# Completion semaphores for loading the first-half expert sums in the final expert stage

A Trainium2 kernel in raw Bass, reviewed for correctness before it was run.

## The reference

~~~python
import numpy as np
import jax
import jax.numpy as jnp
def _softmax(x, axis=-1):
    return jax.nn.softmax(x, axis=axis)
def _gelu(x):
    return jax.nn.gelu(x, approximate=True)
def _silu(x):
    return jax.nn.silu(x)
def _sigmoid(x):
    return jax.nn.sigmoid(x)
def _layernorm(x, axis=-1, eps=1e-05):
    m = jnp.mean(x, axis=axis, keepdims=True)
    v = jnp.var(x, axis=axis, keepdims=True)
    return (x - m) / jnp.sqrt(v + eps)
def _scatter_add(tgt, idx, src, axis=0):
    return tgt.at[idx].add(src)
def _segment_sum(src, seg, n):
    return jax.ops.segment_sum(src, seg, n)
kernel_name = 'mk_audio_tower_d1_tok_audfeat512_r4_d92cd5'
def setup_inputs(seed: int=0):
    np.random.seed(seed)
    _w = jnp.asarray
    def _rec_inputs():
        import jax
        import jax.numpy as jnp
        _rk = jax.random.key(seed)
        x = -0.000392918 + 0.999932 * jax.random.normal(jax.random.fold_in(_rk, 1), (16, 750, 128), jnp.float32)
        return x
    x = _rec_inputs()
    def _L0_tok_setup():
        import jax, jax.numpy as jnp
        import numpy as np
        B, T, C = (8, 1024, 128)
        D = 512
        FACTOR = 2
        TEMP = 1e-05
        key = jax.random.key(seed)
        k = jax.random.split(key, 7)
        s = lambda fan: 1.0 / np.sqrt(fan)
        return {'features': jax.random.normal(k[0], (B, T, C), jnp.float32), 'W1': jax.random.normal(k[1], (C, D), jnp.float32) * s(C), 'b1': jnp.zeros((D,), jnp.float32), 'W2': jax.random.normal(k[2], (D, D), jnp.float32) * s(D), 'b2': jnp.zeros((D,), jnp.float32), 'W3': jax.random.normal(k[3], (D, 1), jnp.float32) * s(D), 'b3': jnp.zeros((1,), jnp.float32), 'factor': FACTOR}
    _L0_tok_all = _L0_tok_setup()
    _L0_tok_in = {k: v for k, v in _L0_tok_all.items() if k in ('W1', 'b1', 'W2', 'b2', 'W3', 'b3')}
    del _L0_tok_all
    def _L0_attn_setup():
        import jax, jax.numpy as jnp
        import numpy as np
        import math
        DIM = 128
        HEADS = 8
        DIM_HEAD = 64
        INNER = HEADS * DIM_HEAD
        B = 2
        N = 512
        def _alibi_slopes(heads):
            def pow2(n):
                start = 2 ** (-2 ** (-(math.log2(n) - 3)))
                return [start * start ** i for i in range(n)]
            if math.log2(heads).is_integer():
                return pow2(heads)
            cp2 = 2 ** math.floor(math.log2(heads))
            return pow2(cp2) + pow2(2 * cp2)[0::2][:heads - cp2]
        def _proj(xp, w1, wd):
            y = jnp.einsum('ed,bdn->ben', w1, xp)
            y = wd[None, :, 0:1] * y[..., :-2] + wd[None, :, 1:2] * y[..., 1:-1] + wd[None, :, 2:3] * y[..., 2:]
            return y
        def _split_heads(y, b, n):
            return y.reshape(b, HEADS, DIM_HEAD, n).transpose(0, 1, 3, 2)
        key = jax.random.key(seed)
        ks = jax.random.split(key, 9)
        s = 0.02
        return {'x': jax.random.normal(ks[0], (B, N, DIM), dtype=jnp.float32), 'gamma': jnp.ones((DIM,), jnp.float32), 'beta': jnp.zeros((DIM,), jnp.float32), 'wq1': jax.random.normal(ks[1], (INNER, DIM), jnp.float32) * s, 'wqd': jax.random.normal(ks[2], (INNER, 3), jnp.float32) * s, 'wk1': jax.random.normal(ks[3], (INNER, DIM), jnp.float32) * s, 'wkd': jax.random.normal(ks[4], (INNER, 3), jnp.float32) * s, 'wv1': jax.random.normal(ks[5], (INNER, DIM), jnp.float32) * s, 'wvd': jax.random.normal(ks[6], (INNER, 3), jnp.float32) * s, 'wout': jax.random.normal(ks[7], (DIM, INNER), jnp.float32) * s}
    _L0_attn_all = _L0_attn_setup()
    _L0_attn_in = {k: v for k, v in _L0_attn_all.items() if k in ('gamma', 'beta', 'wq1', 'wqd', 'wk1', 'wkd', 'wv1', 'wvd', 'wout')}
    del _L0_attn_all
    def _L0_ffn_setup():
        import jax, jax.numpy as jnp
        import numpy as np
        D, H, E, B, S = (128, 512, 16, 8, 2048)
        MAX_GROUP_SIZE = 1024
        MIN_CAPACITY = 8
        CAPACITY_FACTOR = 1.0
        def _group_dims(num_tokens, num_experts):
            num_groups = -(-num_tokens // MAX_GROUP_SIZE)
            while num_tokens % num_groups != 0 or num_groups % num_experts != 0:
                num_groups += 1
            return (num_tokens // num_groups, num_groups)
        key = jax.random.key(seed)
        ks = jax.random.split(key, 6)
        s = 0.02
        return {'x': jax.random.normal(ks[0], (B, S, D), jnp.float32), 'gate_w': jax.random.normal(ks[1], (D, E), jnp.float32) * s, 'w1': jax.random.normal(ks[2], (E, D, H), jnp.float32) * s, 'b1': jnp.zeros((E, H), jnp.float32), 'w2': jax.random.normal(ks[3], (E, H, D), jnp.float32) * s, 'b2': jnp.zeros((E, D), jnp.float32), 'sw1': jax.random.normal(ks[4], (D, H), jnp.float32) * s, 'sb1': jnp.zeros((H,), jnp.float32), 'sw2': jax.random.normal(ks[5], (H, D), jnp.float32) * s, 'sb2': jnp.zeros((D,), jnp.float32)}
    _L0_ffn_all = _L0_ffn_setup()
    _L0_ffn_in = {k: v for k, v in _L0_ffn_all.items() if k in ('gate_w', 'w1', 'b1', 'w2', 'b2', 'sw1', 'sb1', 'sw2', 'sb2')}
    del _L0_ffn_all
    return {'x': x, 'L0_tok_W1': _L0_tok_in['W1'], 'L0_tok_b1': _L0_tok_in['b1'], 'L0_tok_W2': _L0_tok_in['W2'], 'L0_tok_b2': _L0_tok_in['b2'], 'L0_tok_W3': _L0_tok_in['W3'], 'L0_tok_b3': _L0_tok_in['b3'], 'L0_attn_gamma': _L0_attn_in['gamma'], 'L0_attn_beta': _L0_attn_in['beta'], 'L0_attn_wq1': _L0_attn_in['wq1'], 'L0_attn_wqd': _L0_attn_in['wqd'], 'L0_attn_wk1': _L0_attn_in['wk1'], 'L0_attn_wkd': _L0_attn_in['wkd'], 'L0_attn_wv1': _L0_attn_in['wv1'], 'L0_attn_wvd': _L0_attn_in['wvd'], 'L0_attn_wout': _L0_attn_in['wout'], 'L0_ffn_gate_w': _L0_ffn_in['gate_w'], 'L0_ffn_w1': _L0_ffn_in['w1'], 'L0_ffn_b1': _L0_ffn_in['b1'], 'L0_ffn_w2': _L0_ffn_in['w2'], 'L0_ffn_b2': _L0_ffn_in['b2'], 'L0_ffn_sw1': _L0_ffn_in['sw1'], 'L0_ffn_sb1': _L0_ffn_in['sb1'], 'L0_ffn_sw2': _L0_ffn_in['sw2'], 'L0_ffn_sb2': _L0_ffn_in['sb2']}
def reference(x, L0_tok_W1, L0_tok_b1, L0_tok_W2, L0_tok_b2, L0_tok_W3, L0_tok_b3, L0_attn_gamma, L0_attn_beta, L0_attn_wq1, L0_attn_wqd, L0_attn_wk1, L0_attn_wkd, L0_attn_wv1, L0_attn_wvd, L0_attn_wout, L0_ffn_gate_w, L0_ffn_w1, L0_ffn_b1, L0_ffn_w2, L0_ffn_b2, L0_ffn_sw1, L0_ffn_sb1, L0_ffn_sw2, L0_ffn_sb2):
    import jax
    import jax.numpy as jnp
    def _L0_tok_ref(features, W1, b1, W2, b2, W3, b3, factor):
        import jax, jax.numpy as jnp
        import numpy as np
        B, T, C = (8, 1024, 128)
        D = 512
        FACTOR = 2
        TEMP = 1e-05
        Bv, Tv, Cv = features.shape
        Tnew = Tv // factor
        h = jax.nn.gelu(features @ W1 + b1, approximate=False)
        h = jax.nn.gelu(h @ W2 + b2, approximate=False)
        imp = jax.nn.sigmoid((h @ W3 + b3)[..., 0]) + TEMP
        imp = imp / imp.sum(axis=1, keepdims=True) * (Tv / factor)
        cs = jnp.cumsum(imp, axis=1)
        grid = jnp.arange(Tnew, dtype=cs.dtype)
        pc = jnp.maximum(cs[:, :, None] - grid[None, None, :], 0.0)
        Pp = jnp.pad(pc, ((0, 0), (1, 0), (0, 1)))
        Wt = Pp[:, 1:, :-1] - Pp[:, 1:, 1:] - (Pp[:, :-1, :-1] - Pp[:, :-1, 1:])
        Xnew = jnp.einsum('btn,btc->bnc', Wt, features)
        return Xnew
    def _L0_attn_ref(x, gamma, beta, wq1, wqd, wk1, wkd, wv1, wvd, wout):
        import jax, jax.numpy as jnp
        import numpy as np
        import math
        DIM = 128
        HEADS = 8
        DIM_HEAD = 64
        INNER = HEADS * DIM_HEAD
        B = 2
        N = 512
        def _alibi_slopes(heads):
            def pow2(n):
                start = 2 ** (-2 ** (-(math.log2(n) - 3)))
                return [start * start ** i for i in range(n)]
            if math.log2(heads).is_integer():
                return pow2(heads)
            cp2 = 2 ** math.floor(math.log2(heads))
            return pow2(cp2) + pow2(2 * cp2)[0::2][:heads - cp2]
        def _proj(xp, w1, wd):
            y = jnp.einsum('ed,bdn->ben', w1, xp)
            y = wd[None, :, 0:1] * y[..., :-2] + wd[None, :, 1:2] * y[..., 1:-1] + wd[None, :, 2:3] * y[..., 2:]
            return y
        def _split_heads(y, b, n):
            return y.reshape(b, HEADS, DIM_HEAD, n).transpose(0, 1, 3, 2)
        b, n, d = x.shape
        scale = DIM_HEAD ** (-0.5)
        mu = jnp.mean(x, axis=-1, keepdims=True)
        var = jnp.var(x, axis=-1, keepdims=True)
        xn = (x - mu) / jnp.sqrt(var + 1e-05) * gamma + beta
        xp = jnp.pad(xn.transpose(0, 2, 1), ((0, 0), (0, 0), (2, 0)))
        q = _split_heads(_proj(xp, wq1, wqd), b, n) * scale
        k = _split_heads(_proj(xp, wk1, wkd), b, n)
        v = _split_heads(_proj(xp, wv1, wvd), b, n)
        sim = jnp.einsum('bhid,bhjd->bhij', q, k)
        slopes = jnp.asarray(_alibi_slopes(HEADS), dtype=sim.dtype)
        idx = jnp.arange(n)
        bias = -jnp.abs(idx[None, :] - idx[:, None]).astype(sim.dtype)
        sim = sim + bias[None, None] * slopes[None, :, None, None]
        causal = jnp.triu(jnp.ones((n, n), bool), 1)
        sim = jnp.where(causal[None, None], -jnp.finfo(sim.dtype).max, sim)
        attn = jax.nn.softmax(sim, axis=-1)
        out = jnp.einsum('bhij,bhjd->bhid', attn, v)
        out = out.transpose(0, 2, 1, 3).reshape(b, n, INNER)
        return out @ wout.T
    def _L0_ffn_ref(x, gate_w, w1, b1, w2, b2, sw1, sb1, sw2, sb2):
        import jax, jax.numpy as jnp
        import numpy as np
        D, H, E, B, S = (128, 512, 16, 8, 2048)
        MAX_GROUP_SIZE = 1024
        MIN_CAPACITY = 8
        CAPACITY_FACTOR = 1.0
        def _group_dims(num_tokens, num_experts):
            num_groups = -(-num_tokens // MAX_GROUP_SIZE)
            while num_tokens % num_groups != 0 or num_groups % num_experts != 0:
                num_groups += 1
            return (num_tokens // num_groups, num_groups)
        Bn, Sn, Dn = x.shape
        En = gate_w.shape[1]
        T = Bn * Sn
        group_size, num_groups = _group_dims(T, En)
        cap = max(int(round(CAPACITY_FACTOR * group_size * num_groups / En)), MIN_CAPACITY)
        xg = x.reshape(num_groups, group_size, Dn)
        logits = jnp.einsum('gsd,de->gse', xg, gate_w)
        probs = jax.nn.softmax(logits, axis=-1)
        flat_probs = probs.transpose(2, 0, 1).reshape(En, T)
        scores, tok_idx = jax.lax.top_k(flat_probs, cap)
        xf = x.reshape(T, Dn)
        toks = xf[tok_idx]
        h = jax.nn.gelu(jnp.einsum('ecd,edh->ech', toks, w1) + b1[:, None, :])
        y = jnp.einsum('ech,ehd->ecd', h, w2) + b2[:, None, :]
        y = y * scores[..., None]
        routed = jnp.zeros_like(xf).at[tok_idx.reshape(-1)].add(y.reshape(-1, Dn))
        shared = jax.nn.gelu(xf @ sw1 + sb1) @ sw2 + sb2
        out = (routed + shared).reshape(Bn, Sn, Dn)
        return out
    h = _L0_tok_ref(x, L0_tok_W1, L0_tok_b1, L0_tok_W2, L0_tok_b2, L0_tok_W3, L0_tok_b3, 2)
    h = h + _L0_attn_ref(_layernorm(h, axis=-1), L0_attn_gamma, L0_attn_beta, L0_attn_wq1, L0_attn_wqd, L0_attn_wk1, L0_attn_wkd, L0_attn_wv1, L0_attn_wvd, L0_attn_wout)
    h = h + _L0_ffn_ref(_layernorm(h, axis=-1), L0_ffn_gate_w, L0_ffn_w1, L0_ffn_b1, L0_ffn_w2, L0_ffn_b2, L0_ffn_sw1, L0_ffn_sb1, L0_ffn_sw2, L0_ffn_sb2)
    return h
_drawn_inputs = setup_inputs
def setup_inputs(seed=0):
    import zlib
    import numpy as np
    out = dict(_drawn_inputs(seed))
    spreads = {'L0_tok_b1': (0.0, 0.1),
     'L0_tok_b2': (0.0, 0.1),
     'L0_attn_gamma': (1.0, 0.6),
     'L0_attn_beta': (0.0, 0.8),
     'L0_ffn_b1': (0.0, 0.8),
     'L0_ffn_b2': (0.0, 0.555),
     'L0_ffn_sb1': (0.0, 0.624),
     'L0_ffn_sb2': (0.0, 0.1)}
    factors = {'L0_attn_wq1': 8.0,
     'L0_attn_wqd': 8.0,
     'L0_attn_wk1': 8.0,
     'L0_attn_wkd': 8.0,
     'L0_attn_wv1': 8.0,
     'L0_attn_wvd': 8.0,
     'L0_attn_wout': 8.0,
     'L0_ffn_gate_w': 3.493,
     'L0_ffn_w1': 7.403,
     'L0_ffn_w2': 6.708}
    for name, (base, spread) in spreads.items():
        noise = np.random.default_rng([zlib.crc32(name.encode()), seed]).standard_normal(out[name].shape)
        drawn = base * np.exp(spread * noise) if base else spread * noise
        out[name] = jnp.asarray(drawn.astype(out[name].dtype))
    for name, factor in factors.items():
        out[name] = (out[name] * factor).astype(out[name].dtype)
    return out
~~~

## The kernel before

This version failed with a semaphore race:

~~~text
SemaphoreRace: PE (I-16626) waits for semaphore $200 s_first_half_sums_loaded >= 32, which can be met by SP (I-15346) (incremented it to 16), SP (I-15347) (incremented it to 32) and also by SP (I-15350) (incremented it to 80), SP (I-15351) (incremented it to 96): on hardware the wait may pass after either.
~~~

Parts that the change does not touch are left out, as marked.

~~~python
import concourse.bass as bass
from concourse import mybir
from contextlib import ExitStack
F32 = mybir.dt.float32
F32R = mybir.dt.float32r
I32 = mybir.dt.int32
U32 = mybir.dt.uint32
BF16 = mybir.dt.bfloat16
ALU = mybir.AluOpType
ACT = mybir.ActivationFunctionType
AX_X = mybir.AxisListType.X
B, T, C = 16, 750, 128
N = T // 2
PT_ = 125
TT_, NT = T // PT_, N // PT_
D = 512
DC = D // 128
HEADS, DH = 8, 64
E = 16
TOK = B * N
CAP = TOK // E
NE = N + 1
ROW = C + E
GE = E // 2
TEMP, EPS = 1e-5, 1e-5
MASKED = 3.4028234663852886e38
BITS = 30
# ... lines 28 to 41 left out
def build(nc, x, tW1, tb1, tW2, tb2, tW3, tb3, gamma, beta, wq1, wqd, wk1, wkd, wv1, wvd, wout,
          gate_w, ew1, eb1, ew2, eb2, sw1, sb1, sw2, sb2, out):
    ctx = ExitStack()
    with ctx:
        ctx.enter_context(nc.allow_non_contiguous_dma(reason="short vectors, once"))
        def sb(name, shape, dt=F32):
            return ctx.enter_context(nc.sbuf_tensor(name, shape, dt))
        mid = ctx.enter_context(ExitStack())
        def sbm(name, shape, dt=F32):
            return mid.enter_context(nc.sbuf_tensor(name, shape, dt))
        def sem(name):
            return ctx.enter_context(nc.semaphore(name))
        z_dram = nc.dram_tensor("z_scratch", (2 * B, N), F32, kind="Internal").ap()
        table = nc.dram_tensor("token_table", (TOK, ROW), F32, kind="Internal").ap()
        routed = nc.dram_tensor("routed", (TOK, C), F32, kind="Internal").ap()
        routed_b = routed.rearrange("(b n) c -> b n c", n=N)
        table_b = table.rearrange("(b n) c -> b n c", n=N)
        bank = [ctx.enter_context(nc.psum_tensor(f"bank{i}", [128, 512], F32)) for i in range(8)]
# ... lines 60 to 77 left out
        WQKT = sbm("WQKT", [128, 2, 2, D], F32R)
        WVT = sbm("WVT", [128, 2, D], F32R)
        WOT = sbm("WOT", [128, DC, 128])
# ... lines 81 to 85 left out
        XPAD = N + 2
        XE = XPAD + 1
        LN = 7
        READY = 2
        HEAD = 4
        HB = 1
# ... lines 92 to 123 left out
        PASSES = ((0, 0), (0, 1), (1, 0))
# ... lines 125 to 225 left out
        with ExitStack() as one:
            def sb_(name, shape, dt=F32):
                return one.enter_context(nc.sbuf_tensor(name, shape, dt))
            def sem(name):
                return one.enter_context(nc.semaphore(name))
# ... lines 231 to 238 left out
            X = sb_("X", [PT_, 2, TT_, C])
# ... lines 240 to 280 left out
            W_AT = (7, 8, 11, 12)
            block = one.enter_context(nc.Block())
            TOK_W, OTHER_W = 3, 14
# ... lines 284 to 617 left out
        with ExitStack() as two:
            def sb_(name, shape, dt=F32):
                return two.enter_context(nc.sbuf_tensor(name, shape, dt))
            def sem(name):
                return two.enter_context(nc.semaphore(name))
            FIRST, LAST = -1, B + 1
            SEG = (N, N + PT_, 0)
            PW = 2 * N + 3
            TW = N + PT_
# ... lines 627 to 632 left out
            VT = sb_("VT", [128, N])
            QK = sb_("QK", [128, 2, DC, N])
            V = sb_("V", [PT_, 2, NT, D])
            P = sb_("P", [PT_, 4, PW])
# ... lines 637 to 640 left out
            PT = sb_("PT", [128, 2, 4, TW])
            OT = sb_("OT", [128, DC, N])
# ... lines 643 to 736 left out
            PARTS = ((2,), (1, 0))
            ORDER = ((2, 0), (2, 1)), ((1, 0), (0, 0), (1, 1), (0, 1))
# ... lines 739 to 1078 left out
                                                               op0=ALU.mult, op1=ALU.add).then_inc(s_t1, 1)
                                dve.wait_ge(s_t1, n + 1)
                                wait(dve, s_sp, 8 * (m - 1) + 2 * d + 2)
                                nc.vector.scalar_tensor_tensor(out=QK[:, q, d], in0=ps[:, 2:N + 2],
                                                               scalar=qkd[:, q, d, 2:3], in1=tap1[:, q],
                                                               op0=ALU.mult, op1=ALU.add).then_inc(s_qk, 1)
                        if h == 0 and valid(b - 2):
                            m = b - 2
                            dve.wait_ge(s_le, m + 1)
                            nc.vector.reduce_sum(lsum[:], lg[:], AX_X).then_inc(s_lf, 1)
                            dve.wait_ge(s_lf, 3 * m + 1)
                            nc.vector.reciprocal(lrec[:], lsum[:]).then_inc(s_lf, 1)
                            dve.wait_ge(s_lf, 3 * m + 2)
                            nc.vector.tensor_tensor(row[:, :, C:ROW], lg[:],
                                                    lrec[:, :, None].broadcast_to([PT_, NT, E]),
                                                    ALU.mult).then_inc(s_lf, 1)
                        if (b, h) == (B + 1, 3):
                            j = 0
                            dve.wait_ge(s_sy, j + 1)
                            dve.wait_ge(s_hb, j + 1)
                            nc.vector.tensor_tensor(Hall[:, j], Hall[:, j], bS[j][:PT_, :NT * C].rearrange(
                                "p (t c) -> p t c", c=C), ALU.add)
                        if h == 1 and ahead(b + 1):
                            split_n2T(dve, b + 1)
                        if h >= 2 and weights_ahead(b + 3):
                            cell_overlap(dve, b + 3, h - 2)
                        if (b, h) == (0, 1):
                            cumulate(dve, B - HEAD, s_sig, s_zsum, 1)
                        if (b, h) == (0, 3):
                            cumulate(dve, B - HEAD, s_sig, s_zsum, 2)
                        if h == 1 and ahead(b + 2):
                            take_pooled(dve, b + 2, G2)
                        if (b, h) == (0, 6):
                            copy_cs(dve, HEAD, B - HEAD, G2, s_cp)
                            dve.wait_ge(s_csT, 2)
                        if h == 2 and ahead(b + 2):
                            pooled_stats(dve, b + 2)
                        if h == 2 and valid(b - 2):
                            m = b - 2
                            dve.wait_ge(s_pp, m + 1)
                            wait(dve, s_ps, 32 * m)
                            nc.vector.tensor_copy(pTs[:], G2[:E, :N]).then_inc(s_pc, 1)
                        if h == 1 and weights_ahead(b + 3):
                            take_cs(dve, b + 3)
                        if h == 3 and valid(b - 1):
                            m, base = b - 1, LN * (b - 1)
                            dve.wait_ge(s_wo, m + 1)
                            wait(dve, s_gp, 4 * m)
                            nc.vector.tensor_tensor(Hall[:, m], Hall[:, m],
                                                    G2[:PT_, :NT * C].rearrange("p (t c) -> p t c", c=C),
                                                    ALU.add).then_inc(s_g, 1)
                        if h == 4 and valid(b - 1):
                            m, base = b - 1, LN * (b - 1)
                            wait_apart(dve, s_g, base + 1, s_on[0])
                            ln_stats(lambda t: Hall[:, m, t], gstat, gmv, s_g, base + 1)
                        if h == 7 and valid(b - 1):
                            m = b - 1
                            dve.wait_ge(s_lp, m + 1)
                            nc.vector.reduce_max(lmax[:], G2[:PT_, :NT * E].rearrange("p (t e) -> p t e", e=E),
                                                 AX_X).then_inc(s_lm, 1)
                            dve.wait_ge(s_lm, 2 * m + 1)
                            nc.vector.tensor_tensor(lg[:], G2[:PT_, :NT * E].rearrange("p (t e) -> p t e", e=E),
                                                    lmax[:, :, None].broadcast_to([PT_, NT, E]),
                                                    ALU.subtract).then_inc(s_lm, 1)
                bodies(dve, body)
        mid.close()
        EW1 = sb("EW1", [128, 2, D])
        EW2 = sb("EW2", [128, 2, DC, C])
        EB1 = sb("EB1", [128, 2, DC])
        EB2 = sb("EB2", [PT_, 2, C])
        with ExitStack() as three:
            def sb_(name, shape, dt=F32):
                return three.enter_context(nc.sbuf_tensor(name, shape, dt))
            def sem(name):
                return three.enter_context(nc.semaphore(name))
            STEPS = BITS // 2
            NSUB = 5
            SLOT = PT_ // NSUB
            NA = CAP // SLOT
            AW = 16
            COLS = NT * B * GE
            ROUND = 1.5 * 2.0 ** 23
            RING = GE
            COUNTS, TOTALS, SELECTED = 3 * STEPS, STEPS, 9
            THRESHOLD = 4 * STEPS - 1
            LIST_MM = 6
            HOT = 3 + NA + SLOT
            LISTED = HOT + 3
            PASSED = NT + 1
            NB = B - HB
            UNITS = 4 * (NB + 1)
            FIRST_UNITS = 2
            STEP_UNITS = ([FIRST_UNITS + 2 * (k + 1) for k in range(STEPS)],
                          [43, 45, 46, 46, 46, 48, 48, 48, 50, 50, 50, 52, 52, 52, 54])
            LIST_UNITS = (33, 39, 41)
            AHEAD = 3
            GATHERS = (3, 3, 3, 3, 3, 0, 2, 16, 2, 2, 2)
            H_SHARED = (12, 12, 13, 13, 14)
            WIDE = 120
            hS = sb_("hS", [128, 2, DC, N])
            reached = sb_("reached", [128, 3])
            cand = sb_("cand", [128, 3], I32)
            grow = sb_("grow", [128, 1], I32)
            over = sb_("over", [128, N])
            tied = sb_("tied", [128, N])
            ties = sb_("ties", [128, N])
            room = sb_("room", [128, 2])
            chosen = sb_("chosen", [128, N])
            place = sb_("place", [128, N])
            ones_r = sb_("ones_r", [128, N])
            quot = sb_("quot", [PT_, COLS])
            fa = sb_("fa", [PT_, COLS], BF16)
            fb = sb_("fb", [PT_, COLS], BF16)
            pidx = sb_("pidx", [PT_, 1])
            hotA = sb_("hotA", [PT_, COLS // GE, AW, GE], BF16)
            hotB = sb_("hotB", [PT_, SLOT, COLS], BF16)
            diagi = sb_("diagi", [128, GE], I32)
            diag = sb_("diag", [128, GE])
            picked = sb_("picked", [128, SLOT, GE])
            lists = sb_("lists", [128, SLOT])
            listT = sb_("listT", [SLOT, AW, GE])
            spread = sb_("spread", [SLOT, 2 * PT_ - SLOT])
            slots = sb_("slots", [128, N])
            ends = sb_("ends", [128, NT])
            passed = sb_("passed", [128, N])
            tile_of = sb_("tile_of", [128, GE])
            idx = sb_("idx", [PT_, 2, NT, GE], U32)
            tok = sb_("tok", [PT_, RING, NT, ROW])
            tokT = sb_("tokT", [128, 2, N])
            hE = sb_("hE", [128, 2, DC, N])
            yE = sb_("yE", [PT_, 2, NT, C])
            EB2s = sb_("EB2s", [PT_, 2, NT, C])
            zeros = sb_("zeros", [PT_, NT, C])
            sums = sb_("sums", [PT_, B, NT, C])
            CHOSEN_B, LIST_B, SMALL_B = bank[0], bank[3], bank[5]
            TOT, LT, IX = 8, 16, COLS
            H_B, SY_B, EY_B, TOK_B = (bank[6], bank[7]), bank[2], bank[4], bank[1]
            SUM_B = (bank[0], bank[3])
            s_c = sem("s_pool_consts2")
            s_i = sem("s_dve_consts2")
            s_h = sem("s_shared_h_in_psum")
            s_hr = sem("s_shared_h_ready")
            s_y = sem("s_shared_y_in_psum")
            s_yr = sem("s_shared_sum_ready")
            s_zero = sem("s_routed_rows_zeroed")
            s_rl = sem("s_first_half_sums_loaded")
            s_rp = sem("s_first_half_sums_in_psum")
            s_fin = sem("s_output_so_far_ready")
            s_out = sem("s_output_so_far_stored")
            s_n = sem("s_count_ready")
            s_tot = sem("s_total_in_psum")
            s_thr = sem("s_threshold_steps")
            s_sel = sem("s_selection_steps")
            s_m = sem("s_selection_matmuls")
            s_hot = sem("s_onehot_steps")
            s_end = sem("s_passed_tiles_steps")
            s_idx = sem("s_lists_ready")
            s_ew = [sem(f"s_expert_weights{u}") for u in range(2)]
            s_ga = [sem(f"s_tokens_gathered{r}") for r in range(RING)]
            s_tp = sem("s_tokT_in_psum")
            s_tc = sem("s_tokT_ready")
            s_eh = sem("s_expert_h_in_psum")
            s_ehr = sem("s_expert_h_ready")
            s_eb = sem("s_expert_bias_weighed")
            s_ey = sem("s_expert_y_in_psum")
            s_ys = sem("s_expert_y_scored")
            s_sc = sem("s_scattered")
            block = three.enter_context(nc.Block())
            def load_expert(eng, e, u):
                eng.dma_start(EW1[:, u], ew1[e]).then_inc(s_ew[u], 16)
                eng.dma_start(EW2[:, u], ew2[e].rearrange("(k p) n -> p k n", p=128)).then_inc(s_ew[u], 16)
                eng.dma_start(EB1[:, u], eb1[e].rearrange("(m p) -> p m", p=128)).then_inc(s_ew[u], 16)
                eng.dma_start(EB2[:, u], eb2[e].rearrange("(o n) -> o n", o=1).broadcast_to([PT_, C])
                              ).then_inc(s_ew[u], 16)
            @block.sync
            def _(sp):
                for e in range(2):
                    load_expert(sp, e, e)
                sp.wait_ge(s_c, 8)
                for b in range(B):
                    sp.dma_start(routed_b[b].rearrange("(t p) c -> p t c", p=PT_), zeros[:]).then_inc(s_zero, 16)
                for e in range(2, GE + 2):
                    sp.wait_ge(s_ey, e - 1)
                    sp.wait_ge(s_eb, e - 1)
                    load_expert(sp, e, e % 2)
                sp.wait_ge(s_sc, 16 * NT * GE)
                for b in range(B):
                    rows = routed_b[b].rearrange("(t p) c -> p t c", p=PT_)
                    sp.dma_start(sums[:WIDE, b], rows[:WIDE]).then_inc(s_rl, 16)
                    sp.dma_start(sums[WIDE:, b], rows[WIDE:]).then_inc(s_rl, 16)
                for b in range(B):
                    rows = out[b].rearrange("(t p) c -> p t c", p=PT_)
                    sp.wait_ge(s_fin, b + 1)
                    sp.dma_start(rows[:WIDE], Hall[:WIDE, b]).then_inc(s_out, 16)
                    sp.dma_start(rows[WIDE:], Hall[WIDE:, b]).then_inc(s_out, 16)
                for e in range(GE + 2, E):
                    sp.wait_ge(s_ey, e - 1)
                    sp.wait_ge(s_eb, e - 1)
                    load_expert(sp, e, e % 2)
            @block.gpsimd
            def _(pool):
                nc.gpsimd.memset(ones_r[:], 1.0).then_inc(s_c, 1)
                nc.gpsimd.iota(pidx[:], pattern=[[0, 1]], base=0, channel_multiplier=1,
                               allow_small_or_imprecise_dtypes=True).then_inc(s_c, 1)
                nc.gpsimd.memset(hotA[:, :, NA:], 0.0).then_inc(s_c, 1)
                nc.gpsimd.iota(slots[:], pattern=[[1, N]], base=0, channel_multiplier=0,
                               allow_small_or_imprecise_dtypes=True).then_inc(s_c, 1)
                nc.gpsimd.iota(diagi[:], pattern=[[-1, GE]], base=GE, channel_multiplier=1).then_inc(s_c, 1)
                nc.gpsimd.memset(spread[:], 0.0).then_inc(s_c, 1)
                pool.wait_ge(s_c, 6)
                nc.gpsimd.affine_select(out=spread[:], in_=spread[:], compare_op=ALU.not_equal, fill=1.0,
                                        base=PT_ - SLOT, pattern=[[-1, 2 * PT_ - SLOT]],
                                        channel_multiplier=1).then_inc(s_c, 1)
                nc.gpsimd.memset(zeros[:], 0.0).then_inc(s_c, 1)
                def gather(e, k):
                    pool.wait_ge(s_idx, e // GE + 1)
                    nc.gpsimd.indirect_dma_start(
                        out=tok[:, e % RING, k], out_offset=None, in_=table,
                        in_offset=bass.IndirectOffsetOnAxis(ap=idx[:, e // GE, k, e % GE:e % GE + 1], axis=0)
                        ).then_inc(s_ga[e % RING], 16)
                def scatter(e):
                    wait(pool, s_sc, 16 * NT * e)
                    pool.wait_ge(s_ys, NT * (e + 1))
                    for k in range(NT):
                        nc.gpsimd.indirect_dma_start(
                            out=routed if e < GE else out_rows, out_offset=bass.IndirectOffsetOnAxis(
                                ap=idx[:, e // GE, k, e % GE:e % GE + 1], axis=0),
                            in_=yE[:, e % 2, k], in_offset=None, compute_op=ALU.add,
                            bounds_check=TOK - 1, oob_is_err=True).then_inc(s_sc, 16)
                for n in range(NT * AHEAD):
                    gather(n // NT, n % NT)
                n = NT * AHEAD
                pool.wait_ge(s_zero, 16 * B)
                for e in range(E):
                    if e == GE:
                        pool.wait_ge(s_out, 32 * B)
                    scatter(e)
                    for _ in range(GATHERS[e] if e < len(GATHERS) else 0):
                        gather(n // NT, n % NT)
                        n += 1
                pool.wait_ge(s_sc, 16 * NT * E)
                for r in range(RING):
                    pool.wait_ge(s_ga[r], 2 * 16 * NT)
            @block.tensor
            def _(pe):
                def shared(n):
                    turn, q = n // 4, n % 4
                    if q < 2 and turn < NB:
                        b = turn
                        for m in (2 * q, 2 * q + 1):
                            wait(pe, s_hr, 4 * b + m - 1)
                            nc.tensor.matmul(H_B[m % 2][:, :N], SW1[:, m * 128:(m + 1) * 128],
                                             tTall[:, (HB + b) * N:(HB + b + 1) * N], start=True,
                                             stop=True).then_inc(s_h, 1)
                    if q >= 2 and turn > 0:
                        b = turn - 1
                        if q == 2:
                            pe.wait_ge(s_hr, 4 * b + 4)
                            wait(pe, s_yr, b)
                        for i in range(6 * (q - 2), 6 * (q - 1)):
                            t, k = i // DC, i % DC
                            last = nc.tensor.matmul(SY_B[:PT_, t * C:(t + 1) * C],
                                                    hS[:, b % 2, k, t * PT_:(t + 1) * PT_], SW2[:, k],
                                                    start=(k == 0), stop=(k == DC - 1))
                        if q == 3:
                            last.then_inc(s_y, 1)
                def shared_units(first, end):
                    for n in range(first, end):
                        shared(n)
                def place_totals(half):
                    pe.wait_ge(s_sel, SELECTED * half + 2)
                    nc.tensor.matmul(SMALL_B[:, 2:3], same[:], cnt[:, 1:2], start=True, stop=True)
                    nc.tensor.matmul(SMALL_B[:, 3:4], before[:], cnt[:, 2:3], start=True, stop=True).then_inc(s_m, 1)
                def transpose_chosen(half):
                    pe.wait_ge(s_sel, SELECTED * half + 8)
                    nc.tensor.matmul(SMALL_B[:, 4:5], before[:], place[:, N - 1:N], start=True,
                                     stop=True).then_inc(s_m, 1)
                    pe.wait_ge(s_sel, SELECTED * half + 9)
                    for j in range(NT):
                        last = nc.tensor.transpose(CHOSEN_B[:PT_, j * 128:(j + 1) * 128],
                                                   chosen[:, j * PT_:(j + 1) * PT_], ident[:])
                    last.then_inc(s_m, 1)
                def collect(half):
                    hotA2 = hotA[:].rearrange("p c a e -> p (c a e)")
                    pe.wait_ge(s_hot, LISTED * half + HOT)
                    pe.wait_ge(s_c, 3)
                    for c in range(NT * B):
                        last = nc.tensor.matmul(LIST_B[:, 0:SLOT * GE], hotA2[:, c * GE * AW:(c + 1) * GE * AW],
                                                hotB[:, :, c * GE:(c + 1) * GE], start=(c == 0),
                                                stop=(c == NT * B - 1))
                    last.then_inc(s_m, 1)
                def transpose_lists(half):
                    pe.wait_ge(s_hot, LISTED * half + HOT + 2)
                    nc.tensor.transpose(SMALL_B[:SLOT, LT:LT + 128], lists[:], ident[:]).then_inc(s_m, 1)
                def make_indices(half):
                    pe.wait_ge(s_hot, LISTED * half + HOT + 3)
                    pe.wait_ge(s_c, 7)
                    pe.wait_ge(s_i, 2)
                    pe.wait_ge(s_end, PASSED * (half + 1))
                    for a in range(NSUB):
                        at = PT_ - SLOT - a * SLOT
                        nc.tensor.matmul(CHOSEN_B[:PT_, IX:IX + NT * GE], spread[:, at:at + PT_],
                                         listT[:, a:NA:NSUB], start=(a == 0), stop=False)
                    for k in range(NT):
                        last = nc.tensor.matmul(CHOSEN_B[:PT_, IX + k * GE:IX + (k + 1) * GE],
                                                passed[:, k * PT_:(k + 1) * PT_], tile_of[:], start=False,
                                                stop=(k == NT - 1))
                    last.then_inc(s_m, 1)
                def transpose_tokens(e):
                    r = e % RING
                    pe.wait_ge(s_ga[r], 16 * NT * (e // RING + 1))
                    wait(pe, s_tc, e)
                    for k in range(NT):
                        last = nc.tensor.transpose(TOK_B[:, k * PT_:(k + 1) * PT_], tok[:, r, k, 0:C],
                                                   ident[:PT_, :PT_])
                    last.then_inc(s_tp, 1)
                def first_layer(e):
                    u = e % 2
                    pe.wait_ge(s_ew[u], 16 * 4 * (e // 2 + 1))
                    pe.wait_ge(s_tc, e + 1)
                    pe.wait_ge(s_hr, 4 * (H_SHARED[e] if e < len(H_SHARED) else NB))
                    for m in range(DC):
                        wait(pe, s_ehr, 4 * e + m - 1)
                        nc.tensor.matmul(H_B[m % 2][:, :N], EW1[:, u, m * 128:(m + 1) * 128], tokT[:, u],
                                         start=True, stop=True).then_inc(s_eh, 1)
                def second_layer(e):
                    u = e % 2
                    pe.wait_ge(s_ehr, 4 * e + 4)
                    wait(pe, s_ys, NT * e)
                    for t in range(NT):
                        for k in range(DC):
                            last = nc.tensor.matmul(EY_B[:PT_, t * C:(t + 1) * C],
                                                    hE[:, u, k, t * PT_:(t + 1) * PT_], EW2[:, u, k],
                                                    start=(k == 0), stop=(k == DC - 1))
                    last.then_inc(s_ey, 1)
                def bring_sums(first, end):
                    for b in range(first, end):
                        pe.wait_ge(s_rl, 32 * (b + 1))
                        wait(pe, s_fin, b - 1)
                        nc.tensor.matmul(SUM_B[b % 2][:PT_, :NT * C], ident[:PT_, :PT_],
                                         sums[:, b].rearrange("p t c -> p (t c)"), start=True,
                                         stop=True).then_inc(s_rp, 1)
                def search(half, done):
                    for k in range(STEPS):
                        pe.wait_ge(s_n, COUNTS * half + 3 * k + 3)
                        nc.tensor.matmul(SMALL_B[:, TOT:TOT + 3], same[:], cnt[:, 0:3], start=True,
                                         stop=True).then_inc(s_tot, 1)
                        shared_units(done, min(STEP_UNITS[half][k], UNITS))
                        done = min(STEP_UNITS[half][k], UNITS)
                        if half and k == 2:
                            transpose_tokens(0)
                        if half and k >= 3 and k % 3 == 0:
                            first_layer(k // 3 - 1)
                        if half and k >= 3 and k % 3 == 1:
                            transpose_tokens(k // 3)
                            second_layer(k // 3 - 1)
                def expert(e):
                    first_layer(e)
                    if e + 1 < E:
                        transpose_tokens(e + 1)
                    second_layer(e)
                shared_units(0, FIRST_UNITS)
                search(0, FIRST_UNITS)
                done = STEP_UNITS[0][-1]
                place_totals(0)
                shared_units(done, LIST_UNITS[0])
                transpose_chosen(0)
                shared_units(LIST_UNITS[0], LIST_UNITS[1])
                collect(0)
                transpose_lists(0)
                make_indices(0)
                shared_units(LIST_UNITS[1], LIST_UNITS[2])
                search(1, LIST_UNITS[2])
                done = STEP_UNITS[1][-1]
                place_totals(1)
                shared_units(done, done + 2)
                transpose_chosen(1)
                first_layer(4)
                transpose_tokens(5)
                second_layer(4)
                shared_units(done + 2, done + 4)
                first_layer(5)
                collect(1)
                second_layer(5)
                transpose_lists(1)
                make_indices(1)
                transpose_tokens(6)
                shared_units(done + 4, done + 6)
                first_layer(6)
                transpose_tokens(7)
                second_layer(6)
                shared_units(done + 6, UNITS)
                first_layer(7)
                second_layer(7)
                pe.wait_ge(s_idx, 2)
                bring_sums(0, 2)
                transpose_tokens(8)
                bring_sums(2, 6)
                first_layer(8)
                bring_sums(6, 10)
                second_layer(8)
                bring_sums(10, B)
                transpose_tokens(9)
                for e in range(9, E):
                    expert(e)
            @block.scalar
            def _(act):
                def gelu_shared(b):
                    u = b % 2
                    for m in range(DC):
                        act.wait_ge(s_h, 4 * b + m + 1)
                        if m == 0:
                            wait(act, s_y, b - 1)
                        nc.scalar.activation(hS[:, u, m], H_B[m % 2][:, :N], ACT.Gelu_apprx_tanh,
                                             bias=sb1c[:, m:m + 1]).then_inc(s_hr, 1)
                def gelu_expert(e):
                    u = e % 2
                    for m in range(DC):
                        act.wait_ge(s_eh, 4 * e + m + 1)
                        nc.scalar.activation(hE[:, u, m], H_B[m % 2][:, :N], ACT.Gelu_apprx_tanh,
                                             bias=EB1[:, u, m:m + 1]).then_inc(s_ehr, 1)
                    wait(act, s_ys, NT * (e - 1))
                    for k in range(NT):
                        last = nc.scalar.activation(EB2s[:, u, k], EB2[:, u], ACT.Copy,
                                                    scale=tok[:, e % RING, k, C + e:C + e + 1])
                    last.then_inc(s_eb, 1)
                gelu_first = 0
                for e in range(E):
                    before_e = H_SHARED[e] if e < len(H_SHARED) else NB
                    for b in range(gelu_first, before_e):
                        gelu_shared(b)
                    gelu_first = before_e
                    gelu_expert(e)
            @block.vector
            def _(dve):
                def count(half, bits):
                    for k, flags in enumerate((over, tied, ties)):
                        nc.vector.tensor_scalar(flags[:], probsT[:, half], bits[:, k:k + 1].bitcast(F32), 0.0,
                                                ALU.is_ge, ALU.add, accum_out=cnt[:, k:k + 1]).then_inc(s_n, 1)
                def add_shared(first, end):
                    for b in range(first, end):
                        dve.wait_ge(s_y, b + 1)
                        nc.vector.tensor_tensor(Hall[:, HB + b], SY_B[:PT_, :NT * C].rearrange(
                            "p (t c) -> p t c", c=C), Hall[:, HB + b], ALU.add).then_inc(s_yr, 1)
                def summed(units):
                    return min(max(0, (units - 4) // 4), NB)
                def decide(half, n, added):
                    base, limit = THRESHOLD * half, thr[:, half:half + 1]
                    dve.wait_ge(s_tot, TOTALS * half + n + 1)
                    nc.vector.tensor_scalar(reached[:], SMALL_B[:, TOT:TOT + 3], float(CAP),
                                            float(1 << (BITS - 2 - 2 * n)), ALU.is_ge, ALU.mult).then_inc(s_thr, 1)
                    dve.wait_ge(s_thr, base + 4 * n + 1)
                    with nc.allow_low_precision(reason="a sum of three equal powers of two or zeros, exact"):
                        nc.vector.reduce_sum(grow[:], reached[:], AX_X).then_inc(s_thr, 1)
                    dve.wait_ge(s_thr, base + 4 * n + 2)
                    if n < STEPS - 1:
                        nc.vector.scalar_tensor_tensor(out=cand[:], in0=tries[:, n + 1], scalar=limit,
                                                       in1=grow[:, 0:1].broadcast_to([128, 3]), op0=ALU.bitwise_or,
                                                       op1=ALU.bitwise_or).then_inc(s_thr, 1)
                        dve.wait_ge(s_thr, base + 4 * n + 3)
                        count(half, cand)
                        if n > 0:
                            ready = summed(STEP_UNITS[half][n - 1])
                            add_shared(added, ready)
                            added = max(added, ready)
                        if half and n == 2:
                            take_tokens(0)
                        if half and n >= 3 and n % 3 == 1:
                            take_tokens(n // 3)
                            weigh(n // 3 - 1)
                    nc.vector.tensor_tensor(limit, limit, grow[:], ALU.bitwise_or).then_inc(s_thr, 1)
                    dve.wait_ge(s_thr, base + (4 * n + 4 if n < STEPS - 1 else 4 * n + 3))
                    return added
                def select(half, added, upto):
                    base, m, limit = SELECTED * half, LIST_MM * half, thr[:, half:half + 1].bitcast(F32)
                    nc.vector.tensor_scalar(over[:], probsT[:, half], limit, 0.0, ALU.is_gt, ALU.add,
                                            accum_out=cnt[:, 1:2]).then_inc(s_sel, 1)
                    nc.vector.tensor_scalar(tied[:], probsT[:, half], limit, 0.0, ALU.is_equal, ALU.add,
                                            accum_out=cnt[:, 2:3]).then_inc(s_sel, 1)
                    dve.wait_ge(s_sel, base + 2)
                    dve.wait_ge(s_c, 1)
                    nc.vector.tensor_tensor_scan(ties[:], ones_r[:], tied[:], 0.0, ALU.mult,
                                                 ALU.add).then_inc(s_sel, 1)
# ... lines 1562 to 1693 left out
_INS = ['x', 'L0_tok_W1', 'L0_tok_b1', 'L0_tok_W2', 'L0_tok_b2', 'L0_tok_W3', 'L0_tok_b3', 'L0_attn_gamma',
# ... lines 1695 to 1697 left out
_OUTS = [((B, N, C), 'float32')]
def kernel(**inputs):
# ... lines 1700 to 1705 left out
    for name in _INS:
        a = _np.ascontiguousarray(inputs[name])
        arrays[f"in_{name}_dram"] = a
        args.append(nc.dram_tensor(f"in_{name}_dram", a.shape, _mybir.dt.from_np(a.dtype), kind="ExternalInput").ap())
    for i, (shape, dtype) in enumerate(_OUTS):
        dt = _mybir.dt.from_np(_np.dtype(dtype))
        args.append(nc.dram_tensor(f"out_{i}_dram", shape, dt, kind="ExternalOutput").ap())
# ... lines 1713 to 1717 left out
~~~

## The change

After the first eight experts have been scattered into the `routed` scratch, the kernel loads those rows back per batch into `sums`. The tensor engine then brings each batch into PSUM so that it can be added to the output so far. Each batch is loaded by two DMAs, over 120 and 5 partitions. The change gives every batch its own semaphore, so that the tensor engine waits for exactly the two DMAs that fill the batch it is about to read.

~~~diff
--- before.py
+++ after.py
@@ -1220,9 +1220,9 @@
             s_hr = sem("s_shared_h_ready")
             s_y = sem("s_shared_y_in_psum")
             s_yr = sem("s_shared_sum_ready")
             s_zero = sem("s_routed_rows_zeroed")
-            s_rl = sem("s_first_half_sums_loaded")
+            s_rl = [sem(f"s_first_half_sums_loaded{b}") for b in range(B)]
             s_rp = sem("s_first_half_sums_in_psum")
             s_fin = sem("s_output_so_far_ready")
             s_out = sem("s_output_so_far_stored")
             s_n = sem("s_count_ready")
@@ -1263,10 +1263,10 @@
                     load_expert(sp, e, e % 2)
                 sp.wait_ge(s_sc, 16 * NT * GE)
                 for b in range(B):
                     rows = routed_b[b].rearrange("(t p) c -> p t c", p=PT_)
-                    sp.dma_start(sums[:WIDE, b], rows[:WIDE]).then_inc(s_rl, 16)
-                    sp.dma_start(sums[WIDE:, b], rows[WIDE:]).then_inc(s_rl, 16)
+                    sp.dma_start(sums[:WIDE, b], rows[:WIDE]).then_inc(s_rl[b], 16)
+                    sp.dma_start(sums[WIDE:, b], rows[WIDE:]).then_inc(s_rl[b], 16)
                 for b in range(B):
                     rows = out[b].rearrange("(t p) c -> p t c", p=PT_)
                     sp.wait_ge(s_fin, b + 1)
                     sp.dma_start(rows[:WIDE], Hall[:WIDE, b]).then_inc(s_out, 16)
@@ -1412,9 +1412,9 @@
                                                     start=(k == 0), stop=(k == DC - 1))
                     last.then_inc(s_ey, 1)
                 def bring_sums(first, end):
                     for b in range(first, end):
-                        pe.wait_ge(s_rl, 32 * (b + 1))
+                        pe.wait_ge(s_rl[b], 32)
                         wait(pe, s_fin, b - 1)
                         nc.tensor.matmul(SUM_B[b % 2][:PT_, :NT * C], ident[:PT_, :PT_],
                                          sums[:, b].rearrange("p t c -> p (t c)"), start=True,
                                          stop=True).then_inc(s_rp, 1)
~~~

## The check

The check is the build for the chip, then a run in the instruction-level simulator with its race detector on. The run must end, and the outputs must be finite and agree with the reference within bounds. The ways it can end:

A. it passes
B. a data race: two accesses to the same memory (SBUF, PSUM or DRAM) that nothing orders, a PSUM bank conflict among them
C. a semaphore race: a wait that different increments can meet, or an increment or clear that is not ordered with a wait and can change what the wait sees
D. deadlock or hang: instructions wait on each other for ever, whether the build finds the cycle, the simulator stops, or the run times out
E. NaN or inf turns up in an output or on the way
F. wrong values: finite, but they differ from the reference by more than the check allows
G. a read of memory that was never written or still holds another tile's data, or an access out of bounds
H. the build refuses the kernel: no space, an operand or instruction that the hardware rules do not allow, or a check of the builder such as low-precision accumulation
I. the chip stops the program with an error

## The review, before the run

**The old fault.** All 32 loads added 16 to one `s_rl`, and nothing made batch 0's pair finish before batch 2's. The Trainium skill's page "DMA: Bandwidth & Descriptors" says that DMAs from one queue need not complete in order, and advises one semaphore per in-flight slot. A count of 32 therefore named no particular pair.

**New counts.** `s_rl[b]` receives 16 from `sums[:WIDE, b]` and 16 from `sums[WIDE:, b]`, and nothing else. `pe.wait_ge(s_rl[b], 32)` equals the total, so no other set of increments can meet it. `bring_sums` covers (0,2), (2,6), (6,10), (10,16), which is each of the 16 batches once. Nothing is left unwaited.

**`sums`.** Each slice is written once by SP and read once by PE after the wait. Partitions 0–119 and 120–124 are disjoint and complete.

**`routed`.** SP reads after `sp.wait_ge(s_sc, 16 * NT * GE)`, that is 384, exactly the increments of scatters 0–7. Scatter 8 cannot add to `s_sc` before `pool.wait_ge(s_out, 32 * B)`. Those stores come later on SP, so 384 is unambiguous. The zeroing is ordered by `pool.wait_ge(s_zero, 16 * B)`, again a total.

**`s_out`.** It also collects 32 DMAs of 16 on one semaphore. Its only shown waiter takes the total, 512, so the old ambiguity is absent.

**`s_ew[u]`.** Four DMAs make 64 per expert. The next load into slot `u` waits for `s_ey` and `s_eb` of the previous user, so PE's earlier wait has already passed.

**`s_ga[r]`.** It gets 48 per expert. `GATHERS` sums to 39, plus 9 issued ahead, giving 48 gathers. The second round starts with expert 8 after scatter 6 and reaches expert 13 after scatter 7. By then PE has consumed the first-round slots.

**PSUM banks 0 and 3.** They held `CHOSEN_B` and `LIST_B`. `pe.wait_ge(s_idx, 2)` precedes `bring_sums`, so the second list is finished. Reuse between batches waits with `wait(pe, s_fin, b - 1)`, which means batch b-2 has been added. The matmul is 384 fp32 columns wide, within one bank, and is a single start/stop group.

**`Hall` and `out`.** SP stores a batch after `s_fin >= b + 1`. Accumulating scatters into `out_rows` start only after all stores have completed.

**Progress.** SP reaches the sums after scatter 7, which needs expert 7 only. Weights 8 and 9 are loaded before the sums, and weights 10 onwards after the stores. PE's `first_layer(8)` therefore does not wait on a load behind the stores. The remaining dependency is the vector engine's interleaving of the additions with `take_tokens(8)`, which is not shown. If every addition came before `take_tokens(8)`, `first_layer(8)` and batches 6–15 would block each other. The change does not alter that order.

**Semaphore space.** The list adds 15. The failing run called the old one `$200`, the eighth in this stage. If ids run consecutively, the stage spans 193–229 before and ends near 244 after. The chip has 256 per core, of which some are reserved, so about eleven ids lie above that. An allocator that holds more back, or a block that takes many, could refuse. This is a smaller worry.

**Build.** Both shown increments and the shown wait use `s_rl[b]`. A hidden use of `s_rl` as a scalar would break the build, but the vector engine would naturally follow `s_rp`.

**Numerics.** Values do not change. The identity matmul carries fp32 sums as before.

**Least trust.** The vector engine's tail, which adds `SUM_B` into `Hall`, raises `s_fin` and takes the second-half tokens. The old run stopped at PE's first wait on `s_rl`, so nothing behind that wait is known to have been exercised in this form.

A 0.71, B 0.06, C 0.07, D 0.05, E 0.01, F 0.05, G 0.01, H 0.03, I 0.01

Forecast: A.

## The result

The version passed the check. It also gave the right result on a Trainium2 chip.

## Why

The earlier version was stopped by one report: PE waits for `s_first_half_sums_loaded >= 32`, which the first pair of loads meets (16, 32) but a later pair can also meet (80, 96). Counted in the loop, two DMAs of 16 per batch put 80 and 96 on batch 2. The change touches only this semaphore, and the new version passes. Before and after together settle that the shared count was the reported fault.

**Load to matmul.** `s_rl[b]` is raised by only two instructions, `sums[:WIDE, b]` and `sums[WIDE:, b]`, 16 each. `pe.wait_ge(s_rl[b], 32)` asks for their whole sum, so both must have landed, whatever order the 32 loads finish in. The four calls of `bring_sums`, (0, 2), (2, 6), (6, 10) and (10, B), take each batch once.

Three near misses would have broken it (none run). Keeping `32 * (b + 1)` with the new list would stall PE at batch 1, which asks for 64 from a semaphore that ends at 32. Two semaphores chosen by `b % 2` would put batches 0 and 2 on one count, and SP issues all the loads without a wait between batches. A wait for 16 could pass with only part of the batch landed.

**Scatter to load.** `sp.wait_ge(s_sc, 16 * NT * GE)` is 384, the total of scatters 0 to 7. In Pool's program, scatter 8 comes after `pool.wait_ge(s_out, 32 * B)`. The stores that raise `s_out` follow this wait in SP's program. So no later scatter can help meet 384, and none changes the rows being loaded.

**Store to second-half scatter.** `s_out` is still one semaphore for 32 DMAs, the shape that failed on `s_rl`. It is sound here because the wait shown asks for 512, the total. A wait per batch on it would bring back the old fault (not run).

**PSUM reuse.** `SUM_B` is banks 0 and 3, used before for the chosen tokens and the lists. `pe.wait_ge(s_idx, 2)` stands before the first `bring_sums`. Within the loop, `wait(pe, s_fin, b - 1)` lets batch b overwrite a bank only once `s_fin` counts batch b - 2. For b = 2 that is a count of 1. A wait of `b - 2` would permit the overwrite one batch early (not run).

**Progress.** In PE's code, `transpose_tokens(8)` and `bring_sums(2, 6)` come before `first_layer(8)`, and `bring_sums(6, 10)` after it. `first_layer(8)` needs `s_tc >= 9`. The vector engine must therefore take expert 8's tokens before it needs batch 6. Those lines are not printed; the run that ended shows that their order works. Expert 8's weights are loaded before the sums in SP's program, so `first_layer(8)` does not need a load that is queued behind the stores.

**Semaphore count.** The list adds 15. The build accepted it, so space was sufficient; the margin left is not shown.

**Not settled.** The tool text names 80 and 96 and not batch 1's 48 and 64; nothing shown says why. Nothing shows whether the earlier version would have given wrong numbers on a chip. The lines in which the vector engine adds the sums and raises `s_fin` are not printed; that they work is known through the passing check and the chip run.

## On a chip

A simulator pass leaves open the order in which the many DMAs in flight finish on hardware: the Trainium skill's page on DMA bandwidth and descriptors says that completion is not in issue order. The code closes that for these loads, since every shown wait on them asks for the full total of its own semaphore. This version also gave the right result on a Trainium2 chip, though how many completion orders that covered is not shown.

## The review in hindsight

The forecast was right. The deciding step was counting the increments that can reach each semaphore: "`pe.wait_ge(s_rl[b], 32)` equals the total, so no other set of increments can meet it." The same test was then applied to `s_sc` (384) and `s_out` (512), which cleared those two shared counts rather than suspecting them by shape.

Among the worries left open were the vector engine's order around `take_tokens(8)`, and the semaphore space. The first was traced to an order that would block (every addition before `take_tokens(8)`, though batch 6's addition before it would be enough), and was rightly left as a chance because those lines are not printed. The second was estimated from the `$200` in the tool text, with an end near 244 of 256. The passing build and run closed both. The place named as least trusted, the vector engine's tail, held.

No real flaw decided anything.

## What to carry to other kernels

When several DMAs are in flight on one semaphore, a wait for part of their total does not say which of them have landed. Give each group that is awaited separately its own semaphore, and wait for exactly that group's total; where a semaphore stays shared, check for each wait that no increment outside the awaited group can help meet it. When splitting a running count into a list, change the wait's value along with its name, and check that the semaphores still fit in the 256 on the core, of which some are reserved.
